# A change to a kernel

A Trainium2 kernel in raw Bass. Each change is traced through the code before it is run; then its result is given, and at the end why.

## The inputs

The reference program's inputs, by name, type and shape:

~~~text
L0_attn_x: float32 [32, 256, 128]
L0_attn_W_in: float32 [128, 512]
L0_attn_b_in: float32 [512]
L0_attn_conv_w: float32 [256, 1, 4]
L0_attn_conv_b: float32 [256]
L0_attn_W_xp: float32 [256, 32]
L0_attn_b_xp: float32 [32]
L0_attn_W_dt: float32 [256, 256]
L0_attn_b_dt: float32 [256]
L0_attn_A_log: float32 [256, 16]
L0_attn_D_skip: float32 [256]
L0_attn_W_out: float32 [256, 128]
L0_attn_b_out: float32 [128]
L0_attn_alpha: float32 [128]
L0_attn_beta: float32 [128]
L0_ffn_Wg: float32 [128, 8]
L0_ffn_W1: float32 [8, 128, 176]
L0_ffn_W2: float32 [8, 128, 176]
L0_ffn_W3: float32 [8, 176, 128]
L0_ffn_Ws1: float32 [128, 352]
L0_ffn_Ws2: float32 [128, 352]
L0_ffn_Ws3: float32 [352, 128]
~~~

## The kernel

This version passes the check below. Parts that the changes do not touch are left out, as marked.

~~~python
import math
from contextlib import ExitStack
import numpy as np
import concourse.bass as bass
from concourse import mybir
def macaron_kernel(nc, x, W_in, b_in, conv_w, conv_b, W_xp, b_xp, W_dt, b_dt, A_log, D_skip, W_out, b_out,
                   alpha, beta, Wg, W1, W2, W3, Ws1, Ws2, Ws3, out):
    F32, BF16, U32 = mybir.dt.float32, mybir.dt.bfloat16, mybir.dt.uint32
    ALU, ACT = mybir.AluOpType, mybir.ActivationFunctionType
    BATCH, LEN, C = x.shape
    E, _, H = W1.shape
    HS = Ws1.shape[1]
    DI = W_in.shape[1] // 2
    NS = A_log.shape[1]
    TAPS = conv_w.shape[2]
    P = 128
    NSEQ = 2
    TG = NSEQ * LEN
    TILES = TG // P
    G = BATCH // NSEQ
    HALVES = DI // P
    EH = E * H
    NCHUNK = -(-(EH + HS) // P)
    ECHUNK = EH // P
    LAST = EH + HS - (NCHUNK - 1) * P
    SLOTS = 2 * NS
    DI_TG = HALVES * TG
    PAD = TAPS - 1
    LN_EPS, STD_EPS = 1e-5, 1e-6
    PARTS = 3
    KP = 32 * PARTS
    ORDER = list(range(ECHUNK, NCHUNK)) + list(range(ECHUNK))
    def rows(j):
        return LAST if j == NCHUNK - 1 else P
    PLAN = {
        1: ["gate_y"], 2: ["outproj"], 3: ["x1n", "outT"], 4: ["resid_ln"], 5: ["ln_scale"], 6: ["ln_out"],
        7: ["stats1"], 8: ["norm1"], 9: ["xT1"], 10: ["logits1"], 11: ["route1"], 12: ["weights1"], 13: ["wT1"],
        14: ["stats0"], 15: ["norm0"], 16: ["yT0"], 17: ["addy0", "xT0"], 18: ["stats2", "logits0"],
        19: ["norm2", "route0"], 20: ["xT2", "weights0"], 21: ["in0"], 22: ["in1"], 23: ["conv0", "in2"],
        24: ["conv1", "in3"], 25: ["dt0"], 26: ["dt1"], 27: ["xproj"], 28: ["bcparts", "wT0"],
        29: ["delta", "bcT"], 31: ["yT1", "addy1"],
    }
    UP0, UP1 = 0, 15
    MISC_ENTRY = ["xT0", "logits0", "wT0"]
    MISC_LEAD = ["yT0", "xT2", "in0", "in1", "in2", "in3", "dt0", "dt1", "xproj", "bcT"]
    MISC_TAIL = ["outproj", "outT", "xT1", "logits1", "wT1", "yT1"]
    def enters(k):
        return not isinstance(k, int) or 0 <= k + 2 < G
    def lead(k):
        return not isinstance(k, int) or 0 <= k + 1 < G
    def scans(k):
        return not isinstance(k, int) or 0 <= k < G
    def tail(k):
        return not isinstance(k, int) or k >= 1
    def misc_list(k):
        names = (enters(k) * MISC_ENTRY) + (lead(k) * MISC_LEAD) + (tail(k) * MISC_TAIL)
        return [n for s in range(SLOTS) for n in PLAN.get(s, []) if n in names]
    def before(k, names_of):
        if isinstance(k, int):
            return sum(len(names_of(i)) for i in range(-2, k))
        return sum(len(names_of(i)) for i in range(-2, 1)) + (k - 1) * len(names_of(1))
    def turn(k, name):
        return before(k, misc_list) + misc_list(k).index(name) + 1
    def turn_last(k, name):
        after = misc_list(k - 1 if isinstance(k, int) else 0)
        return before(k, misc_list) - (len(after) - 1 - after.index(name))
    def ffn_no(k, f):
        if isinstance(k, int) and k < 1:
            return k + 1
        if isinstance(k, int) and k >= G - 1:
            return 2 * (G - 1) + (k - (G - 1))
        return 2 * k + f
    def route_no(k, step):
        return ffn_no(k, 1) if step.endswith("1") else ffn_no(k + 1, 0)
    def fcount(k, f, per, n):
        return ffn_no(k, f) * per + n
    def f_parity(k, f):
        return ffn_no(k, f) % 2 if isinstance(k, int) else f
    def up_unit(k, slot):
        if UP0 <= slot < UP0 + NCHUNK and lead(k):
            return 0, slot - UP0
        if UP1 <= slot < UP1 + NCHUNK and tail(k):
            return 1, slot - UP1
        return None
    def gate_unit(k, slot):
        return up_unit(k, slot - 1) if slot else None
    def back_unit(k, slot):
        return up_unit(k, slot - 2) if slot > 1 else None
    def iterations(engine, body):
        body(-2, 0)
        body(-1, 1)
        body(0, 0)
        with engine.Fori(1, G - 3, 2) as k:
            body(k, 1)
            body(k + 1, 0)
        for k in range(G - 3, G + 1):
            body(k, k % 2)
    ctx = ExitStack()
    with ctx:
        def sb(name, shape, dt=F32):
            return ctx.enter_context(nc.sbuf_tensor(name, shape, dt))
        def pb(name, shape=(P, TG)):
            return ctx.enter_context(nc.psum_tensor(name, list(shape), F32))
        def sem(name):
            return ctx.enter_context(nc.semaphore(name))
        XS = 4
        xres = sb("xres", [P, XS, TILES, C])
# ... lines 108 to 115 left out
        conv_w_c = sb("conv_w_c", [P, HALVES, TAPS])
# ... lines 117 to 124 left out
        alpha_b = sb("alpha_b", [P, C])
        beta_b = sb("beta_b", [P, C])
# ... lines 127 to 136 left out
        mv = [sb(f"mv{f}", [P, TILES, 2]) for f in range(2)]
        mv1 = sb("mvx", [P, 2, TILES, 2])
        rstd1 = sb("rstdx", [P, 2, TILES])
        mvr = sb("mvr", [P, TILES, 2])
        varp = sb("varp", [P, 4, TILES])
        rstd = [sb(f"rstd{f}", [P, TILES]) for f in range(2)]
        stdr = sb("stdr", [P, 3, TILES])
# ... lines 144 to 160 left out
        NSILU = 4
# ... lines 162 to 165 left out
        xin = sb("xin", [P, HALVES, NSEQ, PAD + LEN])
        conv = sb("conv", [P, HALVES, NSEQ, LEN])
        xconv = [sb(f"xconv{i}", [P, HALVES, TG]) for i in range(2)]
        zs = [sb(f"zs{i}", [P, HALVES, TG]) for i in range(2)]
        dpre = sb("dpre", [P, HALVES, TG])
        dtmp = sb("dtmp", [P, HALVES, TG])
        delta = [sb(f"delta{i}", [P, HALVES, TG]) for i in range(2)]
        du = [sb(f"du{i}", [P, HALVES, TG]) for i in range(2)]
# ... lines 174 to 176 left out
        bcparts = sb("bcparts", [P, TILES, KP], BF16)
        bcT = [sb(f"bcT{i}", [KP, TG], BF16) for i in range(2)]
        NA, NC = 4, 4
# ... lines 180 to 185 left out
        yg = sb("yg", [P, HALVES, TG])
        oT = sb("oT", [P, TG])
        rtok = sb("rtok", [P, TILES, C])
# ... lines 189 to 209 left out
        xin_ready, conv_ready, xconv_ready = sem("xin_ready"), sem("conv_ready"), sem("xconv_ready")
        zs_ready, logterm_ready, softplus_chain = sem("zs_ready"), sem("logterm_ready"), sem("softplus_chain")
        delta_ready, du_ready, bcparts_ready = sem("delta_ready"), sem("du_ready"), sem("bcparts_ready")
        decay_ready, b_full, c_full, crow_ready = sem("decay_ready"), sem("b_full"), sem("c_full"), sem("crow_ready")
        dbx_done, scan_done, prod_done, acc_done = sem("dbx_done"), sem("scan_done"), sem("prod_done"), sem("acc_done")
        yg_ready = sem("yg_ready")
        x_added = sem("x_added")
        dve_stats, dve_route, dve_conv, dve_bc, dve_fin = (sem(n) for n in (
            "dve_stats", "dve_route", "dve_conv", "dve_bc", "dve_fin"))
        class Chain:
            def __init__(self, engine, sem, per, number):
                self.engine, self.sem, self.per, self.at, self.n = engine, sem, per, number * per, 0
            def link(self, ins):
                self.n += 1
                ins.then_inc(self.sem, 1)
                self.engine.wait_ge(self.sem, self.at + self.n)
            def end(self):
                assert self.n == self.per, (self.n, self.per)
        N_CONSTS, N_MADE = 22, 19
        ROUTE_LINKS, FIN_LINKS = 13, 7
        block = ctx.enter_context(nc.Block())
        @block.sync
        def _(sp):
            def load(g, slot):
                sp.dma_start(xres[:, slot, :, :],
                             x[bass.ds(g * NSEQ, NSEQ)].rearrange("b (t p) c -> p (b t) c", p=P)).then_inc(x_loaded, 16)
            def store(g, slot, k):
                sp.wait_ge(misc_taken, turn(k, "yT1"))
                sp.wait_ge(x_loaded, 16 * min(g + XS, G) if isinstance(k, int) else 16 * (g + XS))
                sp.dma_start(out[bass.ds(g * NSEQ, NSEQ)].rearrange("b (t p) c -> p (b t) c", p=P),
                             xres[:, slot, :, :]).then_inc(x_stored, 16)
                sp.wait_ge(x_stored, 16 * (g + 1))
            for g in range(XS):
                load(g, g)
                sp.wait_ge(x_loaded, 16 * (g + 1))
            with sp.Fori(1, G - XS + 1) as k:
                store(k - 1, (k - 1) % XS, k)
                load(k - 1 + XS, (k - 1) % XS)
            for k in range(G - XS + 1, G + 1):
                store(k - 1, (k - 1) % XS, k)
        @block.gpsimd
        def _(pool):
            made = 0
            def made_one(ins):
                nonlocal made
                made += 1
                ins.then_inc(consts_made, 1)
                pool.wait_ge(consts_made, made)
            made_one(nc.gpsimd.memset(ident[:], 0.0))
            made_one(nc.gpsimd.memset(ident_bf[:], 0.0))
# ... lines 260 to 276 left out
            for q in range(PARTS):
                part = sel_w[32 * q:32 * q + 32, :, :]
                made_one(nc.gpsimd.affine_select(out=part, in_=part, compare_op=ALU.is_ge, fill=0.0, base=H - 1,
                                                 pattern=[[-P, ECHUNK], [-1, P]], channel_multiplier=H))
            def power(dst, src, exponent, ready, done, value):
                pool.wait_ge(ready, value)
                nc.gpsimd.tensor_tensor(dst, src, exponent, ALU.pow).then_inc(done, 1)
            def body(k, odd):
                for slot in range(SLOTS):
                    for step in PLAN.get(slot, []):
                        if step == "stats0" and enters(k):
                            power(rstd[0][:], varp[:, 0, :], pow_mhalf[:], var_ready[0], rstd_ready[0], k + 3)
                        elif step == "stats1" and tail(k):
                            power(rstd[1][:], varp[:, 1, :], pow_mhalf[:], var_ready[1], rstd_ready[1], k)
                        elif step == "stats2" and lead(k):
                            power(rstd1[:, 1 - odd, :], varp[:, 2, :], pow_mhalf[:], var_ready[2],
                                  rstd_ready[2], k + 2)
                        elif step == "resid_ln" and tail(k):
                            power(stdr[:, 0, :], varp[:, 3, :], pow_half[:], var_ready[3], rstd_ready[3], k)
                        elif (step == "route0" and enters(k)) or (step == "route1" and tail(k)):
                            n = route_no(k, step) + 1
                            pool.wait_ge(drop_ready, n)
                            nc.gpsimd.tensor_tensor(edrop[:], euler[:], drop[:], ALU.pow).then_inc(edrop_ready, 1)
                    if scans(k) and slot % 2 == 0:
                        s = slot // 2
                        c_all = crow[:, s % NC, :].unsqueeze(1).to_broadcast([P, HALVES, TG])
                        pool.wait_ge(scan_done, NS * k + s + 1)
                        pool.wait_ge(crow_ready, NS * k + s + 1)
                        if s == 0:
                            nc.gpsimd.tensor_tensor(yacc[odd][:], hist[:, s % 2, :, :], c_all, ALU.mult
                                                    ).then_inc(prod_done, 1)
                        else:
                            if s > 2 or not isinstance(k, int) or k > 0:
                                pool.wait_ge(acc_done, (NS - 1) * k + s - 2 + (s == 1))
                            nc.gpsimd.tensor_tensor(prod[:, s % 2, :, :], hist[:, s % 2, :, :], c_all, ALU.mult
                                                    ).then_inc(prod_done, 1)
                        if s > 1:
                            accumulate(k, odd, s - 1)
                        if s == NS - 1:
                            accumulate(k, odd, s)
            def accumulate(k, odd, s):
                pool.wait_ge(prod_done, NS * k + s + 1)
                if s > 1:
                    pool.wait_ge(acc_done, (NS - 1) * k + s - 1)
                nc.gpsimd.tensor_tensor(yacc[odd][:], yacc[odd][:], prod[:, s % 2, :, :], ALU.add
                                        ).then_inc(acc_done, 1)
            iterations(pool, body)
        @block.scalar
        def _(act):
            n_const = 0
            def const(dst, src):
                nonlocal n_const
                n_const += 1
                act.dma_start(dst, src).then_inc(consts_loaded, 16)
            with nc.allow_non_contiguous_dma(reason="small constants in column form"):
                const(a_log[:], A_log.rearrange("(h p) s -> p h s", p=P))
# ... lines 333 to 358 left out
            def take(k, name):
                act.wait_ge(misc_full, turn(k, name))
            def decays(g, par, states):
                for s in states:
                    if s >= NA or not isinstance(g, int) or g > 0:
                        act.wait_ge(scan_done, NS * g + s - NA + 1)
                    if s == 0:
                        act.wait_ge(delta_ready, g + 1)
                    for half in range(HALVES):
                        d = delta[par][:, half, :].rearrange("p (b t) -> p b t", b=NSEQ)
                        ins = nc.scalar.activation(decay[:, s % NA, half, :, 1:LEN], d[:, :, 1:LEN], ACT.Exp,
                                                   scale=a_neg[:, half, s:s + 1])
                    ins.then_inc(decay_ready, 1)
            def copy_c(g, s):
                act.wait_ge(c_full, NS * g + s + 1)
                if s >= NC or not isinstance(g, int) or g > 0:
                    act.wait_ge(prod_done, NS * g + s - NC + 1)
                nc.scalar.activation(crow[:, s % NC, :], ps_bc[:], ACT.Copy).then_inc(crow_ready, 1)
            def body(k, odd):
                nxt = 1 - odd
                for slot in range(SLOTS):
# ... lines 380 to 394 left out
                    for step in PLAN.get(slot, []):
# ... lines 396 to 423 left out
                            nc.scalar.activation(zs[nxt][:, half, :], ps_m[:], ACT.Silu,
                                                 bias=b_in_c[:, HALVES + half:HALVES + half + 1]
                                                 ).then_inc(misc_taken, 1)
                        elif step in ("conv0", "conv1") and lead(k):
                            half = int(step[4])
                            act.wait_ge(conv_ready, HALVES * (k + 1) + half + 1)
                            nc.scalar.activation(xconv[nxt][:, half, :],
                                                 conv[:, half, :, :].rearrange("p b t -> p (b t)"), ACT.Silu,
                                                 bias=conv_b_c[:, half:half + 1]).then_inc(xconv_ready, 1)
                        elif step in ("dt0", "dt1") and lead(k):
                            half = int(step[2])
# ... lines 435 to 437 left out
                            if half == HALVES - 1:
                                act.wait_ge(misc_taken, turn(k, "dt1"))
                                chain = Chain(act, softplus_chain, 2, k + 1)
                                chain.link(nc.scalar.activation(dtmp[:], dpre[:], ACT.Abs))
# ... lines 442 to 450 left out
        def _(dve):
            nc.vector.memset(xin[:, :, :, 0:PAD], 0.0).then_inc(pads_zero, 1)
            nc.vector.memset(decay[:, :, :, :, 0:1], 0.0).then_inc(pads_zero, 1)
            nc.vector.memset(wparts[:], 0.0).then_inc(pads_zero, 1)
            nc.vector.memset(bcparts[:], 0.0).then_inc(pads_zero, 1)
            dve.wait_ge(a_exped, 1)
            nc.vector.tensor_scalar(a_neg[:], a_exp[:], -1.0, None, ALU.mult).then_inc(a_ready, 1)
            nc.vector.memset(mid[:], 0.0).then_inc(pads_zero, 1)
            dve.wait_ge(consts_loaded, 16 * N_CONSTS)
            dve.wait_ge(consts_made, N_MADE)
            dve.wait_ge(pads_zero, 5)
            def plain_wait():
                dve.wait_ge(pads_zero, 5)
            def statistics(src, which, agg, signal_n, number, scale, shift):
                chain = Chain(dve, dve_stats, 2, number)
                for t in range(TILES):
                    ins = nc.vector.bn_stats(bnst[:, which, t, :], src[:, t, :])
                chain.link(ins)
                nc.vector.memset(carrier[:], 0.0)
                for t in range(TILES):
                    ins = nc.vector.bn_aggr(agg[:, t, :], bnst[:, which, t, :])
                chain.link(ins)
                chain.end()
                nc.vector.tensor_scalar(varp[:, which, :], agg[:, :, 1], scale, shift, ALU.mult, ALU.add
                                        ).then_inc(var_ready[which], 1)
            STATS = {"stats0": 0, "stats1": 1, "stats2": 2, "resid_ln": 3}
            def stats_list(k):
                there = {"stats0": enters(k), "stats1": tail(k), "stats2": lead(k), "resid_ln": tail(k)}
                return [STATS[n] for s in range(SLOTS) for n in PLAN.get(s, []) if there.get(n)]
            def stats_no(k, which):
                return before(k, stats_list) + stats_list(k).index(which)
            def normalise(dst, src, agg, inv):
                for t in range(TILES):
                    ins = nc.vector.tensor_scalar(dst[:, t, :], src[:, t, :], agg[:, t, 0:1], inv[:, t:t + 1],
                                                  ALU.subtract, ALU.mult)
                return ins
            def split(chain, whole, rem, rem2, parts, width):
                hi, md, lo = (parts[:, :, 32 * q:32 * q + width] for q in range(PARTS))
                chain.link(nc.vector.tensor_copy(hi, whole))
                chain.link(nc.vector.tensor_tensor(rem, whole, hi, ALU.subtract))
                chain.link(nc.vector.tensor_copy(md, rem))
                chain.link(nc.vector.tensor_tensor(rem2, rem, md, ALU.subtract))
                return nc.vector.tensor_copy(lo, rem2)
            route_chain = fin_chain = None
            def input_term(g, par, s):
                dve.wait_ge(b_full, NS * g + s + 1)
                if s == 0:
                    dve.wait_ge(du_ready, g + 1)
                nc.vector.tensor_tensor(dbx[:, s % 2, :, :], du[par][:],
                                        ps_bc[:].unsqueeze(1).to_broadcast([P, HALVES, TG]), ALU.mult
                                        ).then_inc(dbx_done, 1)
            def body(k, odd):
                nonlocal route_chain, fin_chain
                nxt = 1 - odd
                entering, ahead, behind = (k + 2) % XS, (k + 1) % XS, (k - 1) % XS if tail(k) else 0
                for slot in range(SLOTS):
                    d = gate_unit(k, slot)
                    if d is not None:
# ... lines 509 to 515 left out
                        if j >= ECHUNK:
                            if not isinstance(n, int) or n >= NSILU:
                                dve.wait_ge(down_done, n - NSILU + 1)
                            nc.vector.tensor_tensor(gated[0:r, place, :], silu[0:r, place, :], ps_h2[pos % 2][0:r, :],
                                                    ALU.mult).then_inc(gate_done, 1)
                        else:
                            nc.vector.tensor_tensor(mid[:, pos % 2, :], silu[:, place, :], ps_h2[pos % 2][:], ALU.mult
# ... lines 523 to 528 left out
                    if scans(k) and slot % 2 == 0:
# ... lines 530 to 534 left out
                        nc.vector.tensor_tensor_scan(hist[:, s % 2, :, :].rearrange("p h t -> p (h t)"),
                                                     decay[:, s % NA, :, :, :].rearrange("p h b t -> p (h b t)"),
                                                     dbx[:, s % 2, :, :].rearrange("p h t -> p (h t)"), 0.0,
                                                     ALU.mult, ALU.add).then_inc(scan_done, 1)
                    if d is not None and j < ECHUNK:
                        dve.wait_ge(mid_done, fcount(k, f, ECHUNK, pos - (NCHUNK - ECHUNK) + 1))
# ... lines 541 to 545 left out
                    for step in PLAN.get(slot, []):
                        if step == "stats0" and enters(k):
                            plain_wait()
                            dve.wait_ge(x_loaded, 16 * (k + 3))
                            statistics(xres[:, entering, :, :], 0, mv[0], 0, stats_no(k, 0), 1.0, LN_EPS)
                        elif step == "stats1" and tail(k):
                            plain_wait()
                            dve.wait_ge(x_added, k)
                            statistics(xres[:, behind, :, :], 1, mv[1], 1, stats_no(k, 1), 1.0, LN_EPS)
                        elif step == "stats2" and lead(k):
                            plain_wait()
                            dve.wait_ge(misc_taken, turn(k, "yT0"))
                            statistics(xres[:, ahead, :, :], 2, mv1[:, nxt, :, :], 2, stats_no(k, 2), 1.0, LN_EPS)
                        elif step == "norm0" and enters(k):
                            dve.wait_ge(rstd_ready[0], k + 3)
                            normalise(xn[0], xres[:, entering, :, :], mv[0], rstd[0]).then_inc(norm_ready[0], 1)
                        elif step == "norm1" and tail(k):
                            dve.wait_ge(rstd_ready[1], k)
                            normalise(xn[1], xres[:, behind, :, :], mv[1], rstd[1]).then_inc(norm_ready[1], 1)
                        elif step == "norm2" and lead(k):
                            dve.wait_ge(rstd_ready[2], k + 2)
# ... lines 567 to 609 left out
                            xr = xres[:, behind if f else ahead, :, :].rearrange("p t c -> p (t c)")
                            nc.vector.scalar_tensor_tensor(xr, ps_m[:], 0.5, xr, ALU.mult, ALU.add
                                                           ).then_inc(misc_taken, 1)
                        elif step in ("conv0", "conv1") and lead(k):
                            half = int(step[4])
                            acc = conv[:, half, :, :]
                            dve.wait_ge(misc_taken, turn(k, f"in{half}"))
                            chain = Chain(dve, dve_conv, TAPS - 1, HALVES * (k + 1) + half)
                            ins = nc.vector.tensor_scalar(acc, xin[:, half, :, 0:LEN], conv_w_c[:, half, 0:1], None,
                                                          ALU.mult)
                            for tap in range(1, TAPS):
                                chain.link(ins)
                                ins = nc.vector.scalar_tensor_tensor(acc, xin[:, half, :, tap:tap + LEN],
                                                                     conv_w_c[:, half, tap:tap + 1], acc,
                                                                     ALU.mult, ALU.add)
                            chain.end()
                            ins.then_inc(conv_ready, 1)
                        elif step == "delta" and lead(k):
                            dve.wait_ge(logterm_ready, k + 2)
                            nc.vector.scalar_tensor_tensor(delta[nxt][:], dpre[:], 0.0, dtmp[:], ALU.max, ALU.add
                                                           ).then_inc(delta_ready, 1)
                            dve.wait_ge(delta_ready, k + 2)
                            nc.vector.tensor_tensor(du[nxt][:], delta[nxt][:], xconv[nxt][:], ALU.mult
                                                    ).then_inc(du_ready, 1)
                        elif step == "bcparts" and lead(k):
                            dve.wait_ge(misc_full, turn(k, "xproj"))
                            nc.vector.tensor_tensor(
                                bc[:], ps_m[:, 0:TILES * 2 * NS].rearrange("p (t n) -> p t n", t=TILES),
                                b_xp_b[:].unsqueeze(1).to_broadcast([P, TILES, 2 * NS]), ALU.add
                            ).then_inc(misc_taken, 1)
                            dve.wait_ge(misc_taken, turn(k, "xproj"))
                            chain = Chain(dve, dve_bc, 4, k + 1)
                            split(chain, bc[:], bcrem[:], bcrem2[:], bcparts, 2 * NS).then_inc(bcparts_ready, 1)
                            chain.end()
                        elif step == "gate_y" and tail(k):
# ... lines 645 to 647 left out
                                ins = nc.vector.scalar_tensor_tensor(yg[:, half, :], xconv[nxt][:, half, :],
                                                                     d_c[:, half:half + 1], yacc[nxt][:, half, :],
                                                                     ALU.mult, ALU.add)
                            chain.link(ins)
                            nc.vector.tensor_tensor(yg[:], yg[:], zs[nxt][:], ALU.mult).then_inc(yg_ready, 1)
                            fin_chain = chain
                        elif step == "x1n" and tail(k):
                            normalise(rtok, xres[:, behind, :, :], mv1[:, nxt, :, :], rstd1[:, nxt, :]
                                      ).then_inc(dve_fin, 1)
                            fin_chain.n += 1
                            dve.wait_ge(dve_fin, fin_chain.at + fin_chain.n)
                        elif step == "resid_ln" and tail(k):
                            dve.wait_ge(misc_full, turn(k, "outT"))
                            r2 = rtok[:].rearrange("p t c -> p (t c)")
                            nc.vector.tensor_tensor(r2, r2, ps_m[:], ALU.add).then_inc(misc_taken, 1)
                            plain_wait()
                            dve.wait_ge(misc_taken, turn(k, "outT"))
                            statistics(rtok, 3, mvr, 3, stats_no(k, 3), C / (C - 1), 0.0)
                        elif step == "ln_scale" and tail(k):
                            chain = fin_chain
                            dve.wait_ge(rstd_ready[3], k)
                            chain.link(nc.vector.tensor_scalar(stdr[:, 1, :], stdr[:, 0, :], STD_EPS, None, ALU.add))
                            chain.link(nc.vector.reciprocal(stdr[:, 2, :], stdr[:, 1, :]))
                            chain.link(normalise(rtok, rtok, mvr, stdr[:, 2, :]))
                            chain.link(nc.vector.tensor_tensor(rtok[:], rtok[:],
                                                               alpha_b[:].unsqueeze(1).to_broadcast([P, TILES, C]),
                                                               ALU.mult))
                            chain.link(nc.vector.tensor_tensor(rtok[:], rtok[:],
                                                               beta_b[:].unsqueeze(1).to_broadcast([P, TILES, C]),
                                                               ALU.add))
                            chain.end()
                        elif step == "ln_out" and tail(k):
                            nc.vector.tensor_tensor(xres[:, behind, :, :], xres[:, behind, :, :], rtok[:], ALU.add
                                                    ).then_inc(x_added, 1)
            iterations(dve, body)
        @block.tensor
        def _(pe):
            pe.wait_ge(consts_loaded, 16 * N_CONSTS)
            pe.wait_ge(consts_made, N_MADE)
            def claim(k, name):
                n = turn(k, name) - 1
                if not isinstance(n, int) or n > 0:
                    pe.wait_ge(misc_taken, n)
            def to_rows(src, width, idn, dst):
                for t in range(TILES):
                    ins = nc.tensor.transpose(dst[0:width, t * P:(t + 1) * P], src[:, t, :] if len(src.shape) == 3
                                              else src[:, t * P:(t + 1) * P], idn[:])
                return ins
            def row_c(g, par, s):
                if s or not isinstance(g, int) or g > 0:
                    pe.wait_ge(dbx_done, NS * g + s)
                nc.tensor.matmul(ps_bc[:], sel_bc[:, NS + s, :], bcT[par][:], start=True, stop=True
                                 ).then_inc(c_full, 1)
            def row_b(g, par, s):
                pe.wait_ge(crow_ready, NS * g + s + 1)
                nc.tensor.matmul(ps_bc[:], sel_bc[:, s, :], bcT[par][:], start=True, stop=True).then_inc(b_full, 1)
            def body(k, odd):
                nxt = 1 - odd
                for slot in range(SLOTS):
                    if slot == SLOTS - 2 and lead(k):
                        pe.wait_ge(misc_taken, turn(k, "bcT"))
                        row_c(k + 1, nxt, 0)
                    elif slot == SLOTS - 1 and lead(k):
# ... lines 711 to 714 left out
                    if g is not None and ORDER[g[1]] < ECHUNK:
                        f, pos = g
                        if ORDER[pos] == 0:
                            pe.wait_ge(misc_taken, turn(k, "wT1") if f else turn_last(k, "wT0"))
                        pe.wait_ge(gate_done, fcount(k, f, NCHUNK, pos))
                        nc.tensor.matmul(ps_wb[:], sel_w[:, ORDER[pos], :], wT[f][:], start=True, stop=True
                                         ).then_inc(wb_full, 1)
                    u = up_unit(k, slot)
                    if u is not None:
# ... lines 724 to 727 left out
                        if pos == 0:
                            pe.wait_ge(misc_taken, turn(k, "xT1") if f else turn_last(k, "xT0"))
                        if not isinstance(n, int) or n >= 2:
                            pe.wait_ge(silu_done, n - 1)
                        nc.tensor.matmul(ps_h1[pos % 2][0:r, :], up_w[:, 0, j * P:j * P + r], xnT[f][:],
                                         start=True, stop=True).then_inc(h1_full, 1)
                    d = back_unit(k, slot)
                    if d is not None:
                        fd, posd = d
                        jd = ORDER[posd]
                        rd = rows(jd)
                        pe.wait_ge(gate_done, fcount(k, fd, NCHUNK, posd + 1))
                        if posd == 0 and (not isinstance(k, int) or k >= 0):
                            pe.wait_ge(y_taken, ffn_no(k, fd))
                        nc.tensor.matmul(ps_y[:], down_w[0:rd, jd, :], gated[0:rd, (posd + NCHUNK * f_parity(k, fd)) % NSILU, :], start=(posd == 0),
                                         stop=(posd == NCHUNK - 1)).then_inc(down_done, 1)
                    if u is not None:
                        if not isinstance(n, int) or n >= 2:
                            pe.wait_ge(gate_done, n - 1)
                        nc.tensor.matmul(ps_h2[pos % 2][0:r, :], up_w[:, 1, j * P:j * P + r], xnT[f][:],
                                         start=True, stop=True).then_inc(h2_full, 1)
                    for step in PLAN.get(slot, []):
                        if step == "xT0" and enters(k) or step == "xT1" and tail(k) or step == "xT2" and lead(k):
                            f = int(step[2])
                            pe.wait_ge(norm_ready[f], (k + 3, k, k + 2)[f])
                            claim(k, step)
                            to_rows(xn[f], P, ident, ps_m).then_inc(misc_full, 1)
# ... lines 755 to 761 left out
                        elif step == "wT0" and enters(k) or step == "wT1" and tail(k):
                            pe.wait_ge(wparts_ready, route_no(k, step) + 1)
                            claim(k, step)
                            to_rows(wparts, KP, ident_bf, ps_m[:, 0:TG // 2].bitcast(BF16)).then_inc(misc_full, 1)
                        elif step == "bcT" and lead(k):
                            pe.wait_ge(bcparts_ready, k + 2)
                            claim(k, step)
                            to_rows(bcparts, KP, ident_bf, ps_m[:, 0:TG // 2].bitcast(BF16)).then_inc(misc_full, 1)
                        elif step == "yT0" and lead(k) or step == "yT1" and tail(k):
                            f = int(step[2])
                            pe.wait_ge(y_taken, ffn_no(k, f) + 1)
                            claim(k, step)
                            to_rows(yT[f], P, ident, ps_m).then_inc(misc_full, 1)
# ... lines 775 to 779 left out
                        elif step in ("dt0", "dt1") and lead(k):
                            c = int(step[2])
                            pe.wait_ge(xconv_ready, HALVES * (k + 2))
                            claim(k, step)
                            for half in range(HALVES):
                                ins = nc.tensor.matmul(ps_m[:], w_dt[:, half, c * P:(c + 1) * P],
                                                       xconv[nxt][:, half, :], start=(half == 0),
                                                       stop=(half == HALVES - 1))
                            ins.then_inc(misc_full, 1)
                        elif step == "xproj" and lead(k):
                            claim(k, step)
                            for t in range(TILES):
                                for half in range(HALVES):
                                    ins = nc.tensor.matmul(ps_m[:, t * 2 * NS:(t + 1) * 2 * NS],
# ... lines 794 to 796 left out
                        elif step == "outproj" and tail(k):
                            pe.wait_ge(yg_ready, k)
                            claim(k, step)
                            for half in range(HALVES):
# ... lines 801 to 807 left out
_INS = ["x", "W_in", "b_in", "conv_w", "conv_b", "W_xp", "b_xp", "W_dt", "b_dt", "A_log", "D_skip", "W_out", "b_out",
        "alpha", "beta"]
_FFN = ["Wg", "W1", "W2", "W3", "Ws1", "Ws2", "Ws3"]
def kernel(**inputs):
# ... lines 812 to 815 left out
    for name in [f"L0_attn_{n}" for n in _INS] + [f"L0_ffn_{n}" for n in _FFN]:
        a = np.ascontiguousarray(inputs[name])
        arrays[name] = a
        args.append(nc.dram_tensor(name, a.shape, mybir.dt.from_np(a.dtype), kind="ExternalInput").ap())
    shape = arrays["L0_attn_x"].shape
    out = nc.dram_tensor("out", shape, mybir.dt.float32, kind="ExternalOutput").ap()
# ... lines 822 to 825 left out
~~~

## The check

Each version is built for the chip and then run in the instruction-level simulator with its race detector on. The run must end, and the outputs must be finite and agree with the reference within bounds. A version can fail by a data race, a semaphore race, a deadlock, NaN or inf, wrong values, a read of memory that it has not written, or a refusal by the build. The simulator fills memory that was never written with NaN and refuses most reads of bytes that still belong to an earlier tile.

## Change 1, to the kernel above

~~~diff
--- before.py
+++ after.py
@@ -33,12 +33,12 @@
     def rows(j):
         return LAST if j == NCHUNK - 1 else P
     PLAN = {
-        1: ["gate_y"], 2: ["outproj"], 3: ["x1n", "outT"], 4: ["resid_ln"], 5: ["ln_scale"], 6: ["ln_out"],
-        7: ["stats1"], 8: ["norm1"], 9: ["xT1"], 10: ["logits1"], 11: ["route1"], 12: ["weights1"], 13: ["wT1"],
-        14: ["stats0"], 15: ["norm0"], 16: ["yT0"], 17: ["addy0", "xT0"], 18: ["stats2", "logits0"],
-        19: ["norm2", "route0"], 20: ["xT2", "weights0"], 21: ["in0"], 22: ["in1"], 23: ["conv0", "in2"],
-        24: ["conv1", "in3"], 25: ["dt0"], 26: ["dt1"], 27: ["xproj"], 28: ["bcparts", "wT0"],
-        29: ["delta", "bcT"], 31: ["yT1", "addy1"],
+        1: ["gate_y"], 2: ["x1n", "outproj"], 4: ["outT", "resid"], 5: ["stats3"], 7: ["ln_norm"], 8: ["stats0"],
+        9: ["norm0"], 10: ["stats1"], 11: ["norm1"], 12: ["xT1"], 13: ["logits1"], 14: ["route1", "xT0"],
+        15: ["weights1"], 16: ["yT0", "addy0", "wT1"], 17: ["stats2"], 18: ["norm2", "logits0"],
+        19: ["route0", "xT2"], 20: ["in0", "weights0"], 21: ["in1", "conv0a"], 22: ["in2", "conv0b"],
+        23: ["in3", "conv1a"], 24: ["wT0", "conv1b"], 25: ["xproj"], 26: ["bcparts", "dt0"], 27: ["dt1"],
+        28: ["bcT"], 29: ["delta"], 31: ["yT1", "addy1"],
     }
     UP0, UP1 = 0, 15
     MISC_ENTRY = ["xT0", "logits0", "wT0"]
@@ -212,8 +212,9 @@
         delta_ready, du_ready, bcparts_ready = sem("delta_ready"), sem("du_ready"), sem("bcparts_ready")
         decay_ready, b_full, c_full, crow_ready = sem("decay_ready"), sem("b_full"), sem("c_full"), sem("crow_ready")
         dbx_done, scan_done, prod_done, acc_done = sem("dbx_done"), sem("scan_done"), sem("prod_done"), sem("acc_done")
-        yg_ready = sem("yg_ready")
-        x_added = sem("x_added")
+        ysum_ready, yg_ready = sem("ysum_ready"), sem("yg_ready")
+        ln_ready, ln_scaled, ln_shifted = sem("ln_ready"), sem("ln_scaled"), sem("ln_shifted")
+        mamba_added = sem("mamba_added")
         dve_stats, dve_route, dve_conv, dve_bc, dve_fin = (sem(n) for n in (
             "dve_stats", "dve_route", "dve_conv", "dve_bc", "dve_fin"))
         class Chain:
@@ -226,7 +227,7 @@
             def end(self):
                 assert self.n == self.per, (self.n, self.per)
         N_CONSTS, N_MADE = 22, 19
-        ROUTE_LINKS, FIN_LINKS = 13, 7
+        ROUTE_LINKS, FIN_LINKS = 13, 3
         block = ctx.enter_context(nc.Block())
         @block.sync
         def _(sp):
@@ -282,6 +283,8 @@
                 pool.wait_ge(ready, value)
                 nc.gpsimd.tensor_tensor(dst, src, exponent, ALU.pow).then_inc(done, 1)
             def body(k, odd):
+                nxt = 1 - odd
+                behind = (k - 1) % XS if tail(k) else 0
                 for slot in range(SLOTS):
                     for step in PLAN.get(slot, []):
                         if step == "stats0" and enters(k):
@@ -291,12 +294,29 @@
                         elif step == "stats2" and lead(k):
                             power(rstd1[:, 1 - odd, :], varp[:, 2, :], pow_mhalf[:], var_ready[2],
                                   rstd_ready[2], k + 2)
-                        elif step == "resid_ln" and tail(k):
+                        elif step == "stats3" and tail(k):
                             power(stdr[:, 0, :], varp[:, 3, :], pow_half[:], var_ready[3], rstd_ready[3], k)
                         elif (step == "route0" and enters(k)) or (step == "route1" and tail(k)):
                             n = route_no(k, step) + 1
                             pool.wait_ge(drop_ready, n)
                             nc.gpsimd.tensor_tensor(edrop[:], euler[:], drop[:], ALU.pow).then_inc(edrop_ready, 1)
+                        elif step == "gate_y" and tail(k):
+                            pool.wait_ge(ysum_ready, k)
+                            nc.gpsimd.tensor_tensor(yg[:], yg[:], zs[nxt][:], ALU.mult).then_inc(yg_ready, 1)
+                        elif step == "delta" and lead(k):
+                            pool.wait_ge(delta_ready, k + 2)
+                            nc.gpsimd.tensor_tensor(du[nxt][:], delta[nxt][:], xconv[nxt][:], ALU.mult
+                                                    ).then_inc(du_ready, 1)
+                        elif step == "ln_norm" and tail(k):
+                            pool.wait_ge(ln_ready, k)
+                            nc.gpsimd.tensor_tensor(rtok[:], rtok[:], alpha_b[:].unsqueeze(1).to_broadcast(
+                                [P, TILES, C]), ALU.mult).then_inc(ln_scaled, 1)
+                            pool.wait_ge(ln_scaled, k)
+                            nc.gpsimd.tensor_tensor(rtok[:], rtok[:], beta_b[:].unsqueeze(1).to_broadcast(
+                                [P, TILES, C]), ALU.add).then_inc(ln_shifted, 1)
+                            pool.wait_ge(ln_shifted, k)
+                            nc.gpsimd.tensor_tensor(xres[:, behind, :, :], xres[:, behind, :, :], rtok[:], ALU.add
+                                                    ).then_inc(mamba_added, 1)
                     if scans(k) and slot % 2 == 0:
                         s = slot // 2
                         c_all = crow[:, s % NC, :].unsqueeze(1).to_broadcast([P, HALVES, TG])
@@ -424,7 +444,7 @@
                             nc.scalar.activation(zs[nxt][:, half, :], ps_m[:], ACT.Silu,
                                                  bias=b_in_c[:, HALVES + half:HALVES + half + 1]
                                                  ).then_inc(misc_taken, 1)
-                        elif step in ("conv0", "conv1") and lead(k):
+                        elif step in ("conv0b", "conv1b") and lead(k):
                             half = int(step[4])
                             act.wait_ge(conv_ready, HALVES * (k + 1) + half + 1)
                             nc.scalar.activation(xconv[nxt][:, half, :],
@@ -461,7 +481,7 @@
             dve.wait_ge(pads_zero, 5)
             def plain_wait():
                 dve.wait_ge(pads_zero, 5)
-            def statistics(src, which, agg, signal_n, number, scale, shift):
+            def statistics(src, which, agg, number, scale, shift):
                 chain = Chain(dve, dve_stats, 2, number)
                 for t in range(TILES):
                     ins = nc.vector.bn_stats(bnst[:, which, t, :], src[:, t, :])
@@ -473,9 +493,9 @@
                 chain.end()
                 nc.vector.tensor_scalar(varp[:, which, :], agg[:, :, 1], scale, shift, ALU.mult, ALU.add
                                         ).then_inc(var_ready[which], 1)
-            STATS = {"stats0": 0, "stats1": 1, "stats2": 2, "resid_ln": 3}
+            STATS = {"stats0": 0, "stats1": 1, "stats2": 2, "stats3": 3}
             def stats_list(k):
-                there = {"stats0": enters(k), "stats1": tail(k), "stats2": lead(k), "resid_ln": tail(k)}
+                there = {"stats0": enters(k), "stats1": tail(k), "stats2": lead(k), "stats3": tail(k)}
                 return [STATS[n] for s in range(SLOTS) for n in PLAN.get(s, []) if there.get(n)]
             def stats_no(k, which):
                 return before(k, stats_list) + stats_list(k).index(which)
@@ -491,7 +511,7 @@
                 chain.link(nc.vector.tensor_copy(md, rem))
                 chain.link(nc.vector.tensor_tensor(rem2, rem, md, ALU.subtract))
                 return nc.vector.tensor_copy(lo, rem2)
-            route_chain = fin_chain = None
+            route_chain = fin_chain = conv_chain = conv_last = None
             def input_term(g, par, s):
                 dve.wait_ge(b_full, NS * g + s + 1)
                 if s == 0:
@@ -500,7 +520,7 @@
                                         ps_bc[:].unsqueeze(1).to_broadcast([P, HALVES, TG]), ALU.mult
                                         ).then_inc(dbx_done, 1)
             def body(k, odd):
-                nonlocal route_chain, fin_chain
+                nonlocal route_chain, fin_chain, conv_chain, conv_last
                 nxt = 1 - odd
                 entering, ahead, behind = (k + 2) % XS, (k + 1) % XS, (k - 1) % XS if tail(k) else 0
                 for slot in range(SLOTS):
@@ -547,15 +567,15 @@
                         if step == "stats0" and enters(k):
                             plain_wait()
                             dve.wait_ge(x_loaded, 16 * (k + 3))
-                            statistics(xres[:, entering, :, :], 0, mv[0], 0, stats_no(k, 0), 1.0, LN_EPS)
+                            statistics(xres[:, entering, :, :], 0, mv[0], stats_no(k, 0), 1.0, LN_EPS)
                         elif step == "stats1" and tail(k):
                             plain_wait()
-                            dve.wait_ge(x_added, k)
-                            statistics(xres[:, behind, :, :], 1, mv[1], 1, stats_no(k, 1), 1.0, LN_EPS)
+                            dve.wait_ge(mamba_added, k)
+                            statistics(xres[:, behind, :, :], 1, mv[1], stats_no(k, 1), 1.0, LN_EPS)
                         elif step == "stats2" and lead(k):
                             plain_wait()
                             dve.wait_ge(misc_taken, turn(k, "yT0"))
-                            statistics(xres[:, ahead, :, :], 2, mv1[:, nxt, :, :], 2, stats_no(k, 2), 1.0, LN_EPS)
+                            statistics(xres[:, ahead, :, :], 2, mv1[:, nxt, :, :], stats_no(k, 2), 1.0, LN_EPS)
                         elif step == "norm0" and enters(k):
                             dve.wait_ge(rstd_ready[0], k + 3)
                             normalise(xn[0], xres[:, entering, :, :], mv[0], rstd[0]).then_inc(norm_ready[0], 1)
@@ -610,27 +630,29 @@
                             xr = xres[:, behind if f else ahead, :, :].rearrange("p t c -> p (t c)")
                             nc.vector.scalar_tensor_tensor(xr, ps_m[:], 0.5, xr, ALU.mult, ALU.add
                                                            ).then_inc(misc_taken, 1)
-                        elif step in ("conv0", "conv1") and lead(k):
+                        elif step in ("conv0a", "conv1a") and lead(k):
                             half = int(step[4])
                             acc = conv[:, half, :, :]
                             dve.wait_ge(misc_taken, turn(k, f"in{half}"))
-                            chain = Chain(dve, dve_conv, TAPS - 1, HALVES * (k + 1) + half)
-                            ins = nc.vector.tensor_scalar(acc, xin[:, half, :, 0:LEN], conv_w_c[:, half, 0:1], None,
-                                                          ALU.mult)
-                            for tap in range(1, TAPS):
-                                chain.link(ins)
-                                ins = nc.vector.scalar_tensor_tensor(acc, xin[:, half, :, tap:tap + LEN],
-                                                                     conv_w_c[:, half, tap:tap + 1], acc,
-                                                                     ALU.mult, ALU.add)
-                            chain.end()
-                            ins.then_inc(conv_ready, 1)
+                            conv_chain = Chain(dve, dve_conv, TAPS - 1, HALVES * (k + 1) + half)
+                            conv_chain.link(nc.vector.tensor_scalar(acc, xin[:, half, :, 0:LEN],
+                                                                    conv_w_c[:, half, 0:1], None, ALU.mult))
+                            conv_last = nc.vector.scalar_tensor_tensor(acc, xin[:, half, :, 1:1 + LEN],
+                                                                       conv_w_c[:, half, 1:2], acc, ALU.mult, ALU.add)
+                        elif step in ("conv0b", "conv1b") and lead(k):
+                            half = int(step[4])
+                            acc = conv[:, half, :, :]
+                            for tap in range(2, TAPS):
+                                conv_chain.link(conv_last)
+                                conv_last = nc.vector.scalar_tensor_tensor(acc, xin[:, half, :, tap:tap + LEN],
+                                                                           conv_w_c[:, half, tap:tap + 1], acc,
+                                                                           ALU.mult, ALU.add)
+                            conv_chain.end()
+                            conv_last.then_inc(conv_ready, 1)
                         elif step == "delta" and lead(k):
                             dve.wait_ge(logterm_ready, k + 2)
                             nc.vector.scalar_tensor_tensor(delta[nxt][:], dpre[:], 0.0, dtmp[:], ALU.max, ALU.add
                                                            ).then_inc(delta_ready, 1)
-                            dve.wait_ge(delta_ready, k + 2)
-                            nc.vector.tensor_tensor(du[nxt][:], delta[nxt][:], xconv[nxt][:], ALU.mult
-                                                    ).then_inc(du_ready, 1)
                         elif step == "bcparts" and lead(k):
                             dve.wait_ge(misc_full, turn(k, "xproj"))
                             nc.vector.tensor_tensor(
@@ -648,37 +670,26 @@
                                 ins = nc.vector.scalar_tensor_tensor(yg[:, half, :], xconv[nxt][:, half, :],
                                                                      d_c[:, half:half + 1], yacc[nxt][:, half, :],
                                                                      ALU.mult, ALU.add)
-                            chain.link(ins)
-                            nc.vector.tensor_tensor(yg[:], yg[:], zs[nxt][:], ALU.mult).then_inc(yg_ready, 1)
+                            ins.then_inc(ysum_ready, 1)
                             fin_chain = chain
                         elif step == "x1n" and tail(k):
-                            normalise(rtok, xres[:, behind, :, :], mv1[:, nxt, :, :], rstd1[:, nxt, :]
-                                      ).then_inc(dve_fin, 1)
-                            fin_chain.n += 1
-                            dve.wait_ge(dve_fin, fin_chain.at + fin_chain.n)
-                        elif step == "resid_ln" and tail(k):
+                            fin_chain.link(normalise(rtok, xres[:, behind, :, :], mv1[:, nxt, :, :],
+                                                     rstd1[:, nxt, :]))
+                        elif step == "resid" and tail(k):
                             dve.wait_ge(misc_full, turn(k, "outT"))
                             r2 = rtok[:].rearrange("p t c -> p (t c)")
                             nc.vector.tensor_tensor(r2, r2, ps_m[:], ALU.add).then_inc(misc_taken, 1)
+                        elif step == "stats3" and tail(k):
                             plain_wait()
                             dve.wait_ge(misc_taken, turn(k, "outT"))
-                            statistics(rtok, 3, mvr, 3, stats_no(k, 3), C / (C - 1), 0.0)
-                        elif step == "ln_scale" and tail(k):
+                            statistics(rtok, 3, mvr, stats_no(k, 3), C / (C - 1), 0.0)
+                        elif step == "ln_norm" and tail(k):
                             chain = fin_chain
                             dve.wait_ge(rstd_ready[3], k)
                             chain.link(nc.vector.tensor_scalar(stdr[:, 1, :], stdr[:, 0, :], STD_EPS, None, ALU.add))
                             chain.link(nc.vector.reciprocal(stdr[:, 2, :], stdr[:, 1, :]))
-                            chain.link(normalise(rtok, rtok, mvr, stdr[:, 2, :]))
-                            chain.link(nc.vector.tensor_tensor(rtok[:], rtok[:],
-                                                               alpha_b[:].unsqueeze(1).to_broadcast([P, TILES, C]),
-                                                               ALU.mult))
-                            chain.link(nc.vector.tensor_tensor(rtok[:], rtok[:],
-                                                               beta_b[:].unsqueeze(1).to_broadcast([P, TILES, C]),
-                                                               ALU.add))
                             chain.end()
-                        elif step == "ln_out" and tail(k):
-                            nc.vector.tensor_tensor(xres[:, behind, :, :], xres[:, behind, :, :], rtok[:], ALU.add
-                                                    ).then_inc(x_added, 1)
+                            normalise(rtok, rtok, mvr, stdr[:, 2, :]).then_inc(ln_ready, 1)
             iterations(dve, body)
         @block.tensor
         def _(pe):
@@ -787,6 +798,7 @@
                                                        stop=(half == HALVES - 1))
                             ins.then_inc(misc_full, 1)
                         elif step == "xproj" and lead(k):
+                            pe.wait_ge(xconv_ready, HALVES * (k + 2))
                             claim(k, step)
                             for t in range(TILES):
                                 for half in range(HALVES):
~~~

### Trace

1. Hunks in order.
 - `PLAN` is rescheduled, splitting conv steps into a/b and renaming `resid_ln`, `ln_scale` and `ln_out`.
 - Semaphores: `x_added` goes; `ysum_ready`, `ln_ready`, `ln_scaled`, `ln_shifted`, `mamba_added` arrive. `FIN_LINKS` goes 7 to 3.
 - Pool gains `nxt`, `behind`, the `yg` multiply, the `du` product, the alpha multiply, and beta and residual adds on `rtok` and `xres`; its `resid_ln` power moves to `stats3`.
 - ACT's Silu moves to `conv0b`/`conv1b`.
 - DVE: `statistics` loses an unused argument, `STATS` is renamed, `stats1` waits on `mamba_added`, conv is split, `du`, the `yg` product and the layer-norm tail leave.
 - PE: `xproj` gains a wait on `xconv_ready`.

2. Partly left out: several ACT, DVE and PE step bodies, including who drains `ps_y` and the chain creation at `gate_y`. Nothing below guesses at their contents.

3. Chain counts. FIN_LINKS: `x1n` links once, `ln_norm` links the `tensor_scalar` and the reciprocal: 3, and `chain.end()` asks 3. Conv: the a-step links 1; the b-step links once for each tap in 2..TAPS-1, giving TAPS-1 in all. Order on DVE is 0a (21), 0b (22), 1a (23), 1b (24), so one `conv_chain` variable serves. `conv_chain.link(conv_last)` attaches the increment to an instruction issued in the earlier slot, and the wait follows before the next tap reads `acc`. `int(step[4])` of `conv0b` is 0.

4. Statistics numbering. `stats_list` follows the plan: stats3 (5), stats0 (8), stats1 (10), stats2 (17). Body -2 has 1, body -1 has 2, body 0 has 2, body 1 has 4, so body 1 starts at 5 and a symbolic k starts at 5 + 4(k-1). DVE executes in the same order. The dictionary index for `"stats3"` is 3, matching `varp[:, 3, :]` and `stats_no(k, 3)`.

5. Shared `ps_m` order. `turn` derives from `PLAN`, and engines walk the same list, so moves renumber themselves. Tail order is outproj, outT, xT1, logits1, xT0, yT0, wT1, logits0, xT2, in0..in3, wT0, xproj, dt0, dt1, bcT, yT1. Every misc name appears in the plan.

6. Is `turn_last` wrong for a symbolic k? It uses `misc_list(0)`, which has no tail entries. After xT0 a middle body has two extra entries, wT1 and yT1, so the computed count is two later than xT0 itself. For wT0 the real list has five followers and list 0 has four: one later. Both stay below `before(k)`, all of whose claims belong to body k-1 or earlier bodies. The wait is stricter, never too weak. For k = 1 the preceding list really is list 0, and integer k uses the exact list.

7. Same-slot waits and deadlock. Slot 14: PE's xT0 claim needs logits1 taken, by DVE's `route1` in the same slot, listed first. Slot 16: wT1 claims after yT0 is taken by `addy0`, listed between them. Slot 19: xT2 after `route0`. Slot 26: dt0 after `bcparts`. The old plan had PE depend on a DVE step of the same even slot (28, `bcparts` then `wT0`), and the code before the steps in a slot is not changed. So no backward edge is visible. FFN1's first gate with `ORDER[pos] < ECHUNK`, the one that needs wT1, is at slot 16 + (NCHUNK - ECHUNK), and HS > 0 makes that at least 17, after wT1's slot 16. FFN1 starts at slot 15 with `xT1` at 12.

8. Can xT0, now at 14, overwrite `xnT[0]` while FFN0 still reads it? The layout with UP1 = 15 puts FFN0's last up unit no later than slot 14, and PE issues up matmuls before the steps of a slot. The copy out follows `misc_full` from the later transpose; matmuls complete in program order, as the Trainium skill's TensorE page states. The read is over.

9. Pool cycle check. Slot 1: pool waits `ysum_ready >= k`, DVE slot 1. PE's outproj at slot 2 waits `yg_ready`, pool slot 1. Slot 5: DVE stats3, pool power. Slot 7: DVE waits `rstd_ready[3]` from pool slot 5, then raises `ln_ready`; pool slot 7 does three ops and raises `mamba_added`; DVE stats1 at 10 waits on it. Between these, pool's slot 6 scan product needs only DVE's slot 6. Slot 29: pool's `du` waits `delta_ready >= k+2`, and the first delta, in body -1, makes it 1. All edges point forward. `tail` bodies begin at k = 1, so the k-valued waits start at 1 with one increment per body.

10. Pool operands: are writers ordered? `zs[nxt]` comes from ACT at in2/in3 two bodies back; PE's later claims wait for those takes, DVE's `bcparts` waits on xproj's `misc_full`, and `ysum_ready` follows on DVE. `alpha_b` and `beta_b`: DVE waits `consts_loaded` at its start, before `ln_ready`. `xconv[nxt]`: `xconv_ready` precedes xproj on PE, then DVE, then `delta_ready`. All operands are SBUF, so no PSUM rule is touched. Successive pool ops on `rtok` wait on `ln_scaled` and `ln_shifted`, which meets the skill's warning that consecutive Pool instructions are no barrier.

11. Overwrites after pool reads. `rtok`: the next `x1n` follows stats1's wait on `mamba_added`. `zs[nxt]`: in2 of body k comes after outproj, which waited `yg_ready`. `delta`, `xconv`: DVE's first input term waits `du_ready` before anything two bodies later. `du[nxt]`: earlier input terms fed scans that pool itself awaited via `scan_done`. `yg`: DVE's next write follows outT's `misc_full`, after outproj read it.

12. `xres` slots. Pool writes behind = (k-1) % 4; entering is (k+2) % 4 and ahead (k+1) % 4; for k = 1: 0, 3, 2. `x1n` read slot 0 before `ln_ready`. `addy1` and the store come after DVE's `mamba_added` wait. `stats0` at slot 8 waits `16 * (k + 3)`; the load of group k+2 follows body k-1's yT1, already issued, or is among the first four.

13. Removed waits. DVE's wait on `delta_ready` served the moved `du`; pool waits instead. xproj now precedes dt0, whose `xconv_ready` wait had covered it; the added `pe.wait_ge(xconv_ready, HALVES * (k + 2))` equals all increments through body k. Delta at 29 needs ACT's softplus at dt1, slot 27.

14. Weighing. No fault is found. The riskiest new access is pool's in-place add into `xres[:, behind, :, :]`, closed by `dve.wait_ge(mamba_added, k)` before stats1 and by `ln_ready` before it. Residual risk lies in left-out step bodies. The forecast is a pass.

Verdict before the run: it passes the check (chance of passing: 86 in 100).

### Result

The version passed the check.

## Why change 1 passed

A near version failed with a data race:

~~~text
RaceCondition: Single-core race (core 0)
READ(xconv0) without proper synchronization with prior op WRITE(xconv0) which is Activation instruction #49, but this READ is only synchronized with Activation instructions through #48.
Prior Instruction I-1206 : ACT Activation wait:S[conv_ready]>=2 out=[dt.float32@xconv0_set+512:[[1024, 128], [1, 512]]] in=[dt.float32@conv_set+512:[[1024, 128], [1, 512]], dt.float32@conv_b_c_set+1:[[2, 128], [1, 1]], 1, 0] func=ActivationFunctionType.Silu  update:S[xconv_ready]++1
[cut]
~~~

From that version to this one:

~~~diff
--- before.py
+++ after.py
@@ -799,4 +799,5 @@
                             ins.then_inc(misc_full, 1)
                         elif step == "xproj" and lead(k):
+                            pe.wait_ge(xconv_ready, HALVES * (k + 2))
                             claim(k, step)
                             for t in range(TILES):
~~~

A place easy to break was `xproj`. In the old `PLAN` it stood at slot 27, after `dt0` at 25, and `dt0` carries `pe.wait_ge(xconv_ready, HALVES * (k + 2))`; PE's later work inherited that wait. The new `PLAN` puts `xproj` at 25 and `dt0` at 26, with ACT's second Silu at `conv1b`, slot 24. The added `pe.wait_ge(xconv_ready, HALVES * (k + 2))` before `claim(k, step)` supplies the order again. Both Silus of a leading body increment `xconv_ready`, starting in body -1, so the wait equals every increment through body k.

The near version lacks only that line. Its message names I-1206, a Silu that waits `conv_ready>=2` and writes `xconv0` at offset 512. With HALVES = 2, `HALVES * (k + 1) + half + 1` gives 2 for k = -1, half 1. The read is ordered only through Activation #48, one instruction short. `claim` waits on `misc_taken`, which these Silus do not raise. The message as cut here does not print the reading instruction and the operands of the `xproj` matmul are left out; it is likely that matmul, since the one differing line stands before it. The rule is the message's: a read must be synchronized with the earlier write.

The trace in hindsight. Step 13 decided it: it saw `xproj` move ahead of `dt0` and closed this with the added wait. Step 14 named pool's add into `xres` as riskiest instead; the near run points to `xproj`.

Step 9 is false in "pool's slot 6 scan product needs only DVE's slot 6". At slot 6, s = 3, and pool also waits on `crow_ready`, raised by ACT, and on `acc_done`. The finding of no cycle stands, since the run ended.

Step 1 is loose in "renaming": the diff splits `resid_ln` into `resid` and `stats3`, replaces `ln_scale` by `ln_norm`, and removes `ln_out`, whose add pool now does under `ln_norm`.

Step 7's "taken, by DVE's `route1`" rests on left-out lines, as do its `g` for the gate and the chain creation in step 3. The pass settles for this run the doubts over deadlock, `xnT[0]` reuse and the `rtok` and `xres` moves to pool; it says nothing of the chip.

To carry over. When a schedule change moves a step ahead of another on the same engine, check which semaphore wait of the overtaken step had been covering the moved step's reads, and that the moved step now carries it.
